# A change to a kernel

A Trainium2 kernel in raw Bass. Each change is traced through the code before it is run; then its result is given, and at the end why.

## The inputs

From the reference program:

~~~python
kernel_name = 'mk_decoder_postln_d2_seqx_r4_a55b09'
~~~

The reference program's inputs, by name, type and shape:

~~~text
x: float32 [4, 1024, 256]
ctx_1024: float32 [4, 77, 256]
L0_attn_rel_pos: float32 [1]
L0_attn_Wq: float32 [256, 256]
L0_attn_Wk: float32 [256, 256]
L0_attn_Wv: float32 [256, 256]
L0_attn_Wo: float32 [256, 256]
L0_xattn_W_out: float32 [256, 256]
L0_xattn_b_out: float32 [256]
L0_ffn_router_w: float32 [256, 64]
L0_ffn_router_b: float32 [64]
L0_ffn_w1: float32 [64, 256, 64]
L0_ffn_b1: float32 [64, 64]
L0_ffn_w2: float32 [64, 64, 256]
L0_ffn_b2: float32 [64, 256]
L0_ffn_sw1: float32 [2, 256, 512]
L0_ffn_sb1: float32 [2, 512]
L0_ffn_sw2: float32 [2, 512, 256]
L0_ffn_sb2: float32 [2, 256]
L1_attn_w_q: float32 [64, 256]
L1_attn_w_k: float32 [64, 256]
L1_attn_w_v: float32 [64, 256]
L1_attn_w_o: float32 [256, 64]
L1_attn_gate: float32 [1]
L1_attn_memory: float32 [64, 64]
L1_attn_memory_norm: float32 [64]
L1_xattn_W_q: float32 [256, 256]
L1_xattn_W_k: float32 [256, 256]
L1_xattn_W_v: float32 [256, 256]
L1_xattn_W_o: float32 [256, 256]
L1_xattn_b_o: float32 [256]
L1_ffn_router_w: float32 [8, 256]
L1_ffn_w_gate: float32 [8, 512, 256]
L1_ffn_w_up: float32 [8, 512, 256]
L1_ffn_w_down: float32 [8, 256, 512]
~~~

## The kernel

This version passes the check below. Parts that the changes do not touch are left out, as marked.

~~~python
from contextlib import ExitStack
import numpy as np
import concourse.bass as bass
from concourse import mybir
F32 = mybir.dt.float32
ALU = mybir.AluOpType
ACT = mybir.ActivationFunctionType
AX = mybir.AxisListType
P = 128
NB, SEQ, DM = 4, 1024, 256
NT = NB * SEQ
KC = DM // P
# ... lines 13 to 16 left out
RH, RD = 8, 32
MEM = 64
STEPS = SEQ // P
LN_EPS = 1e-5
CLIP = 1e-6
E0, H0, HS, ES = 64, 64, 512, 2
E1, H1, K1 = 8, 512, 2
K0 = 8
R0 = P
# ... lines 26 to 31 stand in the diff
CAP = NT + P
ROW = DM + 4
class Banks:
    def __init__(self, jobs, rings, uses):
        self.place, turn = {}, {r: 0 for r in rings}
        for job, ring in jobs:
            k = rings[ring][turn[ring] % len(rings[ring])]
            turn[ring] += 1
            self.place[job] = (k, uses.get(k, 0))
            uses[k] = uses.get(k, 0) + 1
def take(nc, sems, name):
    sems.append(nc.alloc_semaphore(name))
    return sems[-1]
class Shared:
    def __init__(self, nc, sems):
        self.full = {k: take(nc, sems, f"full{k}") for k in ("w", 0, 1, 2, 3)}
        self.free = {k: take(nc, sems, f"free{k}") for k in ("w", 0, 1, 2, 3)}
        self.uses = {}
        self.dve_step, self.pool_step = Count(take(nc, sems, "dve_step")), Count(take(nc, sems, "pool_step"))
        self.turned, self.ready = take(nc, sems, "turned"), take(nc, sems, "ready")
# ... lines 52 to 57 stand in the diff
    def __call__(self, ins):
        self.link.n += 1
# ... lines 60 to 66 stand in the diff
        for stage, ahead, part in sequence:
            if 0 <= n - ahead < STEPS:
                order.append((stage, n - ahead, part))
    return order
def drained(order):
    job = ("rank", STEPS - 2, 0)
# ... lines 73 to 78 stand in the diff
    out = []
    for job in order:
        out.append(job)
        if job in behind:
            out.append(("late", STEPS * K0 + 1 - len(behind) + behind.index(job), 0))
    return out
def bank_jobs(order):
    return [(job, "wide" if job[0] in WIDE else "narrow") for job in order if job[0] not in MARKS]
SEQUENCE0 = [
# ... lines 88 to 98 left out
SEQUENCE1 = [
    ("x1t", 2, 0), ("x1t", 2, 1), ("wout", 3, 0), ("wout", 3, 1), ("q", 2, 0), ("rank", 4, 0), ("q", 2, 1),
    ("ln2", 3, 0), ("put", 4, 0), ("lqk", 1, 0), ("mx", 2, 0), ("lv", 1, 0), ("sig", 1, 0), ("x2t", 3, 0),
    ("mx", 2, 1), ("x2t", 3, 1), ("kvt", 1, 0), ("rt", 3, 0), ("mx", 2, 2), ("tri", 1, 0), ("tri", 1, 1),
    ("mx", 2, 3), ("num", 1, 0), ("num", 1, 1), ("top", 3, 0), ("mt", 2, 0), ("up", 1, 0),
    ("sc", 2, 0), ("ct", 1, 0), ("x0t", 0, 0), ("x0t", 0, 1),
    ("sc", 2, 1), ("wo", 1, 0), ("wo", 1, 1), ("pv", 2, 0),
    ("sc", 2, 2), ("ln1", 1, 0), ("pv", 2, 1), ("sc", 2, 3), ("pv", 2, 2), ("pv", 2, 3),
# ... lines 107 to 115 stand in the diff
    E = experts
    R, K = (R0, K0) if first else (R1, K1)
    TS = NB * P
    with ExitStack() as ctx:
        def sb(name, shape, dt=F32):
            return ctx.enter_context(nc.sbuf_tensor(f"{name}_{layer}", shape, dt))
        def sem(name):
            return take(nc, sems, f"{name}_{layer}")
        wide = ctx.enter_context(nc.psum_tensor(f"wide_{layer}", [P, 4, 512], F32))
        psum = {k: ctx.enter_context(nc.psum_tensor(f"bank{k}_{layer}", [P, 512], F32)) for k in range(4)}
        psum["w"] = wide
        ident = sb("ident", [P, P])
        head_mask = sb("head_mask", [P, P // XD])
# ... lines 129 to 137 left out
        router = sb("router", [P, KC, E])
# ... lines 139 to 144 left out
        x1t = sb("x1t", [P, KC, TS])
        z2 = [sb("z2", [P, NB, DM])]
# ... lines 147 to 154 stand in the diff
        rden = sb("rden", [P, 2, KC * P])
        x2t = sb("x2t", [P, KC, TS])
# ... lines 157 to 161 left out
        before = sb("before", [P, P])
# ... lines 163 to 168 left out
        late = sb("late", [P, NB, E])
        chosen = sb("chosen", [P, NB, E])
        counts = sb("counts", [P, NB + 1, E])
# ... lines 172 to 178 stand in the diff
            scale_qk = sb("scale_qk", [P, 4, P])
            decay_s = sb("decay_s", [P, 2])
            block_mask = sb("block_mask", [P, P])
            state_mask = sb("state_mask", [P, 2, 4, RD])
# ... lines 183 to 191 stand in the diff
            ctx_rows = prob[0:CTX, 0, 0:NB * DM].rearrange("k (b n) -> k b n", b=NB)
            total = sb("total", [P, NB, 2, RD])
            state = sb("state", [P, NB, 2, 4, RD])
            ot = sb("ot", [P, KC, TS])
            x2s = sb("x2s", [P, NB, DM])
            rest = sb("rest", [P, NB, E])
            cw = sb("cw", [P, NB, E])
# ... lines 199 to 205 stand in the diff
            wk = sb("wk", [P, KC, DM])
            wv = sb("wv", [P, KC, DM])
            memory = sb("memory", [P, MEM + 1])
# ... lines 209 to 214 left out
            sig = sb("sig", [P, 2, 2, P])
# ... lines 216 to 220 left out
            den = sb("den", [P, 2, 3, 4])
# ... lines 222 to 229 stand in the diff
            placed = sb("placed", [P, NB, K1, E])
        full, free = shared.full, shared.free
        consts = sem("consts")
# ... lines 233 to 248 left out
        if first:
            cw_done = sem("cw_done")
            sent_cols = sem("sent_cols")
# ... lines 252 to 257 left out
        def filled(eng, job):
            k, use = plan.place[job]
            eng.wait_ge(full[k], use + 1)
            return psum[k]
        def emptied(eng, job):
            k, use = plan.place[job]
            eng.wait_ge(free[k], use + 1)
        def empties(ins, job):
            ins.then_inc(free[plan.place[job][0]], 1)
# ... lines 267 to 275 left out
        loads = [(ident[:], d["ident"]), (head_mask[:], d["head_mask"]), (causal[:], d["causal"]),
                 (wout[:], col(d["wout"])), (bout[:], d["bout"]), (router[:], col(d["router"])),
                 (before[:], d["before"]), (ones_sq[:], d["ones_sq"]),
                 (ctx_t, d["ctx_t"].rearrange("b (c p) n -> p b c n", p=P))]
# ... lines 280 to 296 left out
        def begin_here(eng):
            for of_before, count in over:
                eng.wait_ge(of_before, count)
        @block.sync
        def _(sp):
# ... lines 302 to 307 left out
            def load_t(i):
                span = slice(i * P, (i + 1) * P)
                if first:
                    for b in range(NB):
                        sp.dma_start(xt[:, i % 2, :, b * P:(b + 1) * P],
                                     src_t[b, :, span].rearrange("(c p) n -> p c n", p=P)).then_inc(xt_in[i % 2], 16)
# ... lines 314 to 316 left out
            for dst_ap, src_ap in loads:
                sp.dma_start(dst_ap, src_ap).then_inc(consts, 16)
# ... lines 319 to 324 left out
            for n in range(STEPS + 3):
                i = n - 2 if first else n - 3
                if first:
# ... lines 328 to 333 stand in the diff
                    prefetch(sp, 1)
                if not first and 2 <= n < STEPS:
                    filled(sp, ("x1t", n - 2, 0))
                    filled(sp, ("x1t", n - 2, 1))
# ... lines 338 to 342 left out
                if 0 <= i < STEPS:
                    span = slice(i * P, (i + 1) * P)
                    if first:
                        emptied(sp, ("x2t", i, 0))
                        emptied(sp, ("x2t", i, 1))
                        for b in range(NB):
                            at = b * SEQ + i * P
                            sp.dma_start(dst_t[:, at:at + P].rearrange("(c p) n -> p c n", p=P),
                                         x2t[:, :, b * P:(b + 1) * P]).then_inc(sent_cols, 16)
# ... lines 352 to 356 left out
                    else:
                        sp.wait_ge(x2_done, NB * (i + 1))
                        sp.dma_start(out_rows[span], x2[:, i % 2]).then_inc(sent_rows[i % 2], 16)
# ... lines 360 to 367 left out
            for k, done in enumerate(sent_rows):
                sp.wait_ge(done, 16 * len(range(k, STEPS, len(sent_rows))))
            if first:
                sp.wait_ge(sent_cols, 64 * STEPS)
# ... lines 372 to 374 left out
        def _(pool):
# ... lines 376 to 388 left out
            nc.gpsimd.memset(peak[:], 0.0).then_inc(pool_ready, 1)
# ... lines 390 to 395 left out
            pool.wait_ge(consts, 16 * len(loads))
            if first:
                for n in range(ES):
                    nc.gpsimd.tensor_tensor(b2[:], b2[:], sb2[0:E, n], ALU.add).then_inc(pool_ready, 1)
                    pool.wait_ge(pool_ready, POOL_READY - 1 + n)
            for stage, i, part_no in order:
# ... lines 402 to 420 left out
                if stage == "put" and not first:
                    pool.wait_ge(slot_done, i + 1)
                    for b in range(NB):
                        for k in range(K1):
                            pool.indirect_dma_start(
                                out=lists, out_offset=bass.IndirectOffsetOnAxis(ap=slots[:, b, i, k:k + 1], axis=0),
                                in_=x2[:, i % 2, b, :], in_offset=None).then_inc(scattered[i % 2], 16)
# ... lines 428 to 430 left out
        def _(act):
            def move(out, in_, job):
                empties(nc.scalar.activation(out, in_, ACT.Copy), job)
            begin_here(act)
            if not first:
                act.wait_ge(consts, 16 * len(loads))
                nc.scalar.activation(small[:, 0:1], gate[:], ACT.Exp, scale=-1.0).then_inc(gate_exp, 1)
# ... lines 438 to 443 stand in the diff
                if stage == "mix":
                    ps = filled(act, job)
                    move(ot[:, :, p * 2 * P:(p + 1) * 2 * P], ps[:].rearrange("p (c n) -> p c n", c=KC), job)
                if stage in ("x0t", "x1t", "x2t"):
                    out = {"x0t": xt, "x1t": x1t, "x2t": x2t}[stage]
                    ps = filled(act, job)
                    if stage == "x2t" and first and i:
                        act.wait_ge(sent_cols, 64 * i)
# ... lines 452 to 764 left out
        def _(pe):
            mm, tr = nc.tensor.matmul, nc.tensor.transpose
# ... lines 767 to 771 left out
            def fills(ins, job):
                ins.then_inc(full[plan.place[job][0]], 1)
# ... lines 774 to 778 left out
            pe.wait_ge(consts, 16 * len(loads))
            if not first:
                for b in range(NB):
# ... lines 782 to 786 left out
                    for c in range(KC):
                        ins = mm(out[0:CTX, DM:2 * DM], ctx_t[:, b, c], wv[:, c], start=c == 0, stop=c == KC - 1)
                    fills(ins, ("key", b, 0))
            pe.wait_ge(ready, READY)
            if first:
# ... lines 792 to 797 stand in the diff
# ... lines 798 to 821 left out
                if stage == "ret":
                    for a in range(4):
                        emptied(pe, ("qk", i, a))
                    for bb in range(2):
                        for g in range(2):
                            for r in range(4):
                                at = (bb * 2 + g) * P
# ... lines 829 to 1022 left out
        if first:
            put_of = [(scattered[k], 16 * NB * K0 * len(range(k, STEPS - 1, 3))) for k in range(3)]
            over = [(sent_rows[0], 16 * STEPS), (sent_cols, 64 * STEPS), (sent_place, 16 * STEPS),
                    (sent_cw, 16 * STEPS), (slot_done, STEPS), put_of[2]]
            over += [(blank[k], 16 * len(blanks(k))) for k in range(STEPS)]
# ... lines 1028 to 1042 stand in the diff
                order.append(("unit", unit[0]))
                if to_send:
                    order.append(("send", to_send.pop()))
                if unit[0] and unit[0] % UNITS == 0:
# ... lines 1047 to 1050 left out
        for _ in range(n):
# ... lines 1052 to 1057 left out
        for _ in range(n):
# ... lines 1059 to 1078 left out
    if to_send:
        order.append(("send", to_send.pop()))
    sums(STEPS * K0)
# ... lines 1082 to 1088 stand in the diff
    with ExitStack() as ctx:
        def sb(name, shape, dt=F32):
            return ctx.enter_context(nc.sbuf_tensor(f"e_{name}", shape, dt))
        def sem(name):
# ... lines 1093 to 1103 stand in the diff
        same = last_x2.rearrange("p b n -> p (b n)").rearrange("p (b k e) -> p b k e", b=2, k=K0)
        ident = sb("ident", [P, P])
        routed = sb("routed", [P, 2, NB * E0])
        slots_f = sb("slots_f", [P, NB, STEPS, K0])
        tile_no = sb("tile_no", [P, NB * K1])
        w2 = sb("w2", [P, E0, DM + 1])
        b1 = sb("b1", [P, 2, E0 // 2])
# ... lines 1111 to 1113 left out
        of_page = sb("of_page", [P, 4])
        plan_i = sb("plan_i", [1, QUADS, 4], I32)
        x = sb("x", [P, NX, 2, 2, DM])
        xt = sb("xt", [P, 2, 2, 2, KC, P])
        w1s = sb("w1s", [P, NW1, 2, 2, KC, H0])
        w2s = sb("w2s", [P, NW2, 2, DM + 1])
# ... lines 1120 to 1132 stand in the diff
        turned = shared_sems.turned
        x_in = [sem(f"x_in{n}") for n in range(NX)]
        x_full, xt_done = sem("x_full"), sem("xt_done")
        staged = sem("staged")
# ... lines 1137 to 1147 stand in the diff
        routed_in = sem("routed_in")
        stats_done, mv_done, ve_done, rstd = sem("stats_done"), sem("mv_done"), sem("ve_done"), sem("rstd")
# ... lines 1150 to 1157 stand in the diff
                loads2.append((b1[h * H0:(h + 1) * H0, q], d["b1"][q * H0:(q + 1) * H0, :]))
        PLANNED = 8
        by_step = src.rearrange("(b s) n -> s b n", b=NB)
        out_by_step = dst.rearrange("(b s) n -> s b n", b=NB)
        def begin_here(eng):
            for of_before, count in over:
                eng.wait_ge(of_before, count)
# ... lines 1165 to 1230 left out
        def late_on_pool(pool, n):
# ... lines 1232 to 1237 left out
        def late_on_vector(dve, n):
# ... lines 1239 to 1242 left out
            if n == STEPS * K0 - K0 + 4:
# ... lines 1244 to 1254 stand in the diff
                sp.dma_start(x[:, j % NX], rows_of(lists, j)).then_inc(x_in[j % NX], 16)
# ... lines 1256 to 1258 left out
            def load_rows(s):
                if s:
                    sp.wait_ge(base_sent, 16 * s)
                sp.dma_start(base, by_step[s * P:(s + 1) * P]).then_inc(base_in, 16)
            def send_base(s):
                sp.wait_ge(sy_used, s + 1)
                sp.dma_start(out_by_step[s * P:(s + 1) * P], base).then_inc(base_sent, 16)
            def load_w2(h):
# ... lines 1267 to 1280 stand in the diff
            load_route(0)
            shared = 2
            for kind, n in order:
                if kind == "quad":
                    if n == 0:
                        for of_before, count in put_before:
                            sp.wait_ge(of_before, count)
                        sp.wait_ge(put, 16 * NB * K0)
# ... lines 1289 to 1294 left out
                if kind == "weigh" and n % 6 == 0 and n:
# ... lines 1296 to 1303 stand in the diff
                    if n + 1 < STEPS:
                        load_rows(n + 1)
            store_quad(QUADS - 1)
            for n in range(NY):
                sp.wait_ge(sent[n], 16 * len(range(n, QUADS, NY)))
            sp.wait_ge(base_sent, 16 * STEPS)
        @block.gpsimd
        def _(pool):
            of_last, count = placed
            pool.wait_ge(of_last, count)
            for b in range(NB):
                for k in range(K0):
                    pool.indirect_dma_start(
                        out=lists, out_offset=bass.IndirectOffsetOnAxis(ap=last_slots[:, b, k:k + 1], axis=0),
                        in_=last_x2[:, b, :], in_offset=None).then_inc(put, 16)
# ... lines 1319 to 1327 left out
        def _(act):
            def move(out, in_):
                return nc.scalar.activation(out, in_, ACT.Copy)
            def turn_out(j):
                act.wait_ge(x_full, j + 1)
                move(xt[:, j % 2].rearrange("p h a c n -> p h (a c n)"), xp[:]).then_inc(xt_done, 1)
            def rows_out(j):
                if j >= NY:
# ... lines 1336 to 1350 stand in the diff
                    act.wait_ge(h_full, n + 1)
                    act.wait_ge(staged, 8 * (n + 1))
                    for a in range(2):
                        nc.scalar.activation(ht[:, n % 2, a], hp[:, a * R0:(a + 1) * R0], ACT.Silu,
                                             bias=w2s[:, n % NW2, a, DM:DM + 1]).then_inc(h_done, 1)
# ... lines 1356 to 1360 left out
        def _(dve):
            step = [0]
            def work(ins):
                step[0] += 1
                ins.then_inc(plan, 1)
                dve.wait_ge(plan, step[0])
            def stage(j):
                _, chosen = nc.values_load_multi_w_load_instructions(plan_i[0:1, j, :], engines=[mybir.EngineType.DVE],
# ... lines 1369 to 1382 left out
            dve.wait_ge(consts2, 16 * len(loads2))
# ... lines 1384 to 1389 left out
            work(ins)
            work(nc.vector.tensor_reduce(sums[:], passed, AX.X, ALU.add))
            work(nc.vector.tensor_copy(of_page_i[:, 0], sums[:]))
            work(nc.vector.tensor_scalar(of_page_i[:, 1], of_page_i[:, 0], E0 - 1, None, ALU.bitwise_and))
            work(nc.vector.tensor_copy(of_page[:], of_page_i[:, 1]))
            dve.wait_ge(turned, 1)
            work(nc.vector.tensor_copy(plan_i[:], hp[0:1, :].rearrange("p (g n) -> p n g", g=4)[:, 0:QUADS]))
            assert step[0] == PLANNED, step
            def begin():
                dve.wait_ge(w2_in, 32)
                nc.vector.tensor_copy(w2[:].rearrange("p (g q) n -> p q g n", q=2)[:, :, :, DM], b1[:]).then_inc(plan, 1)
                dve.wait_ge(plan, PLANNED + 1)
                dve.wait_ge(w_in, 16)
                stage(0)
            for kind, n in order:
# ... lines 1405 to 1409 left out
                if kind == "weigh":
# ... lines 1411 to 1415 left out
                    else:
                        dve.wait_ge(put, 16 * NB * K0)
# ... lines 1418 to 1426 left out
                        ins = nc.vector.tensor_reduce(weights[:, pair, s, :], same, AX.X, ALU.add)
# ... lines 1428 to 1434 stand in the diff
                                                      base[:, pair], ALU.add)
                    ins.then_inc(sy_used, 1)
# ... lines 1437 to 1441 left out
        def _(pe):
            mm, tr = nc.tensor.matmul, nc.tensor.transpose
# ... lines 1444 to 1453 left out
            def inward(j):
                pe.wait_ge(staged, 8 * j + 4)
                pe.wait_ge(xt_done, j + 1)
                if j:
                    pe.wait_ge(h_done, 2 * j)
                for a in range(2):
                    for c in range(KC):
                        for h in range(2):
                            ins = mm(hp[h * H0:(h + 1) * H0, a * R0:(a + 1) * R0], w1s[:, j % NW1, h, a, c],
                                     xt[:, j % 2, h, a, c], start=c == 0, stop=c == KC - 1)
                ins.then_inc(h_full, 1)
            def outward(j):
                pe.wait_ge(h_done, 2 * (j + 1))
                if j:
                    pe.wait_ge(y_done, j)
                for a in range(2):
                    for h in range(2):
                        lanes = slice(h * H0, (h + 1) * H0)
# ... lines 1472 to 1509 stand in the diff
                        rows_in(0)
                    if n + 1 < QUADS:
                        rows_in(n + 1)
                    inward(n)
# ... lines 1514 to 1517 left out
        kept = [(stored[s % NA], 16 * (s // NA + 1)) for s in range(STEPS)]
        over = [(sent[n], 16 * len(range(n, QUADS, NY))) for n in range(NY)] + [(base_sent, 16 * STEPS)]
        return over, kept, late_on_pool, late_on_vector
PAGES1_OF_STEP = [(NB * P * K1 * (s + 1) + E1 * (R1 - 1)) // R1 for s in range(STEPS)]
def gated_order():
    at = {}
    def put(T, item):
# ... lines 1525 to 1538 left out
    put(PAGES1, ("out", STEPS * NB - 2))
    put(PAGES1, ("out", STEPS * NB - 1))
    order = []
    for T in range(PAGES1):
        order += [("tile", T)] + at.get(T, [])
    return order + at[PAGES1]
def gated_phase(nc, sems, shared, d, wg, wu, w_in, lists, page_ends, results, slots, weights, src, dst, block, over,
                put_before):
    HC = H1 // P
    I32 = mybir.dt.int32
    NX, NY, NG, NA, NW = 3, 3, 4, 3, 3
    UNITS1 = STEPS * NB
    order = gated_order()
    with ExitStack() as ctx:
        def sb(name, shape, dt=F32):
            return ctx.enter_context(nc.sbuf_tensor(f"d_{name}", shape, dt))
        def sem(name):
            return take(nc, sems, f"d_{name}")
        def bank(name):
            return ctx.enter_context(nc.psum_tensor(f"d_{name}", [P, 512], F32))
        gp, up = [bank(f"gp{k}") for k in range(2)], [bank(f"up{k}") for k in range(2)]
        xp, hp, yp = bank("xp"), bank("hp"), [bank(f"yp{k}") for k in range(2)]
        ident = sb("ident", [P, P])
        tile_no = sb("tile_no", [P, NB * K1])
        passed = sb("passed", [P, STEPS * E1])
        sums = sb("sums", [P, 1])
        of_page_i = sb("of_page_i", [P, 2], I32)
        of_page = sb("of_page", [P, 1])
        expert_i = sb("expert_i", [1, P], I32)
        x = sb("x", [P, NX, DM])
        xt = sb("xt", [P, 2, KC, P])
# ... lines 1570 to 1580 left out
        consts, wd_in = sem("consts"), sem("wd_in")
        plan = sem("plan")
# ... lines 1583 to 1593 left out
        loads = [(ident[:], d["ident"]), (tile_no[:], d["tile_no"].rearrange("p b k -> p (b k)"))]
        PLANNED = 6
        by_step = src.rearrange("(b s) n -> s b n", b=NB)
        def begin_here(eng):
            for of_before, count in over:
                eng.wait_ge(of_before, count)
# ... lines 1600 to 1602 left out
        def _(sp):
# ... lines 1604 to 1615 left out
            for dst_ap, src_ap in loads:
                sp.dma_start(dst_ap, src_ap).then_inc(consts, 16)
# ... lines 1618 to 1624 left out
            for kind, n in order:
# ... lines 1626 to 1632 left out
                if kind == "out":
# ... lines 1634 to 1638 left out
                    sp.dma_start(dst[at:at + P, :], acc[:, s % NA, b]).then_inc(stored[s % NA], 16)
# ... lines 1640 to 1691 left out
            def work(ins):
                step[0] += 1
                ins.then_inc(plan, 1)
                dve.wait_ge(plan, step[0])
# ... lines 1696 to 1754 left out
        def _(pe):
# ... lines 1756 to 1766 left out
            def inward(T):
                pe.wait_ge(xt_done, T + 1)
                if T >= 2:
                    pe.wait_ge(h_done, T - 1)
                for n, (out, full) in enumerate(((gp, g_full), (up, u_full))):
                    pe.wait_ge(staged, 2 * T + n + 1)
                    for a in range(HC):
                        for c in range(KC):
                            ins = mm(out[T % 2][:, a * P:(a + 1) * P], ws[:, T % NW, n, c, a * P:(a + 1) * P],
                                     xt[:, T % 2, c], start=c == 0, stop=c == KC - 1)
                    ins.then_inc(full, 1)
                    if n == 0 and T + 1 < PAGES1:
                        rows_in(T + 1)
            def outward(T):
                e = expert(T)
                pe.wait_ge(h_done, T + 1)
                if T >= 2:
                    pe.wait_ge(y_done, T - 1)
                for c in range(HC):
                    ins = mm(yp[T % 2][:, 0:DM], h[:, T % 2, c * P:(c + 1) * P],
                             wd_flat[:, bass.ds(e * (HC * DM) + c * DM, DM)], start=c == 0, stop=c == HC - 1)
                ins.then_inc(y_full, 1)
            begin_here(pe)
            pe.wait_ge(consts, 16 * len(loads))
            pe.wait_ge(plan, PLANNED - 1)
            tr(hp[0:1, 0:P], of_page[:], ident[:]).then_inc(shared.turned, 1)
            rows_in(0)
            pe.wait_ge(plan, PLANNED)
# ... lines 1795 to 1801 left out
def decoder(nc, a, out):
    def scratch(name, shape):
        return nc.dram_tensor(name, shape, F32, kind="Internal").ap()
    res1, res1_t = scratch("res1", [NT, DM]), scratch("res1_t", [DM, NT])
    lists0, results0 = scratch("lists0", [ROWS0, DM]), scratch("results0", [ROWS0, DM])
    mid = scratch("mid", [NT, DM])
    route0 = scratch("route0", [STEPS, 2, P, NB * E0])
    res2 = scratch("res2", [NT, DM])
# ... lines 1810 to 1816 stand in the diff
                  wq=a["L1_wq"], wk=a["L1_wk"], wv=a["L1_wv"], wout=a["L1_wout"], bout=a["L1_bout"],
                  router=a["L1_router"])
    with ExitStack() as ctx:
        big = ctx.enter_context(nc.sbuf_tensor("big", [P, 4 * 4096], F32))
        sems = []
        w_in = ctx.enter_context(nc.semaphore("w_in"))
        page_ends0 = ctx.enter_context(nc.sbuf_tensor("page_ends0", [P, STEPS, E0], F32))
# ... lines 1824 to 1828 left out
        halves = [big[:, n * 8192:(n + 1) * 8192] for n in range(2)]
        as_cols = [t.rearrange("p (c n) -> p c n", c=KC) for t in halves]
        def load_layer0(sp, n):
            sp.dma_start(as_cols[0], a["L0_w1"].rearrange("(c p) n -> p c n", p=P)).then_inc(w_in, 16)
        def load_layer1(sp, n):
            sp.dma_start(as_cols[n], a[("L1_wg", "L1_wu")[n]].rearrange("(c p) n -> p c n", p=P)).then_inc(w_in, 16)
# ... lines 1835 to 1854 stand in the diff
def shape_constants():
    gamma = 1.0 - 2.0 ** (-5.0 - np.arange(RH))
    at = np.arange(P)
    diff = at[None, :] - at[:, None]
    table = np.where(diff >= 0, gamma[:, None, None] ** np.maximum(diff, 0), 0.0) * RD ** -0.5
    return {
        "ident": np.eye(P),
# ... lines 1862 to 1873 left out
        "tile_no": np.broadcast_to(np.arange(ROWS1), (P, ROWS1)),
# ... lines 1875 to 1913 left out
~~~

## The check

Each version is built for the chip and then run in the instruction-level simulator with its race detector on. The run must end, and the outputs must be finite and agree with the reference within bounds. A version can fail by a data race, a semaphore race, a deadlock, NaN or inf, wrong values, a read of memory that it has not written, or a refusal by the build. The simulator fills memory that was never written with NaN and refuses most reads of bytes that still belong to an earlier tile. The race detector takes semaphore waits and drains, with what follows from them, as order. Queue order serves between TensorE's matmuls and transposes, except in the row-tile case below; on another engine it does not order a compute instruction's write after an earlier compute instruction's read, whatever the distance. It also counts as data races, when nothing orders them, two engines on one PSUM bank and 32-partition quadrant, reads included; two matmuls from different row tiles of one tiling mode into one bank and quadrant; and two Pool instructions in which different Q7 cores both read or both write the same 16 partitions, the cores being counted from each operand's start partition. A wait on an engine's compute instruction covers its earlier compute instructions. Most reads of SBUF or PSUM bytes last written under another tensor's name are refused, padding included.

## Change 1, to the kernel above

~~~diff
--- before.py
+++ after.py
@@ -26,6 +26,8 @@
 QUADS0 = -(-(NT * K0 // R0 + E0 - 1) // 4)
 ROWS0 = 4 * QUADS0 * R0
 CLEAR = 16
+UNITS = ES * HS // P
+TOTAL = STEPS * UNITS
 R1 = P
 PAGES1 = (NT * K1 + E1 * (R1 - 1)) // R1
 ROWS1 = NT * K1 // P + E1
@@ -52,6 +54,50 @@
 class Count:
     def __init__(self, sem):
         self.sem, self.n = sem, 0
+class SharedExperts:
+    def __init__(self, nc, ctx, sems):
+        def sb(name, shape):
+            return ctx.enter_context(nc.sbuf_tensor(f"shared_{name}", shape, F32))
+        self.sw2, self.sw1 = sb("sw2", [P, UNITS, DM]), sb("sw1", [P, KC, ES * HS])
+        self.sx, self.sh, self.sb1 = sb("sx", [P, 2, KC, NB * P]), sb("sh", [P, 2, NB * P]), sb("sb1", [P, UNITS])
+        self.sw1_in, self.sw2_in, self.sb1_in = (take(nc, sems, f"shared_{n}_in") for n in ("sw1", "sw2", "sb1"))
+        self.sx_in = [take(nc, sems, f"shared_sx_in{k}") for k in range(2)]
+        self.full, self.done = take(nc, sems, "shared_full"), take(nc, sems, "shared_done")
+        self.out_full = take(nc, sems, "shared_out_full")
+    def load_rows(self, sp, src_t, s):
+        for b in range(NB):
+            at = b * SEQ + s * P
+            sp.dma_start(self.sx[:, s % 2, :, b * P:(b + 1) * P],
+                         src_t[:, at:at + P].rearrange("(c p) n -> p c n", p=P)).then_inc(self.sx_in[s % 2], 16)
+    def inward(self, nc, pe, n, sp_h):
+        s, u = n // UNITS, n % UNITS
+        if n == 0:
+            pe.wait_ge(self.sw1_in, 16 * ES)
+        if u == 0:
+            pe.wait_ge(self.sx_in[s % 2], 64 * (s // 2 + 1))
+        if n:
+            pe.wait_ge(self.done, n)
+        for c in range(KC):
+            ins = nc.tensor.matmul(sp_h, self.sw1[:, c, u * P:(u + 1) * P], self.sx[:, s % 2, c], start=c == 0,
+                                   stop=c == KC - 1)
+        ins.then_inc(self.full, 1)
+    def activate(self, nc, act, n, sp_h):
+        if n == 0:
+            act.wait_ge(self.sb1_in, 16)
+        act.wait_ge(self.full, n + 1)
+        nc.scalar.activation(self.sh[:, n % 2], sp_h, ACT.Silu, bias=self.sb1[:, n % UNITS:n % UNITS + 1])\
+            .then_inc(self.done, 1)
+    def outward(self, nc, pe, n, sp_y):
+        u = n % UNITS
+        if n == 0:
+            pe.wait_ge(self.sw2_in, 16)
+        pe.wait_ge(self.done, n + 1)
+        for b in range(NB):
+            ins = nc.tensor.matmul(sp_y[b // 2][:, b % 2 * DM:(b % 2 + 1) * DM], self.sh[:, n % 2, b * P:(b + 1) * P],
+                                   self.sw2[:, u], start=u == 0 and b % 2 == 0, stop=u == UNITS - 1,
+                                   skip_group_check=True)
+        if u == UNITS - 1:
+            ins.then_inc(self.out_full, 1)
 class Step:
     def __init__(self, eng, link):
         self.eng, self.link = eng, link
@@ -60,7 +106,7 @@
         ins.then_inc(self.link.sem, 1)
         self.eng.wait_ge(self.link.sem, self.link.n)
 WIDE = ("ret", "mx", "sc")
-MARKS = ("ln1", "ln2", "top", "put", "sig", "late")
+MARKS = ("ln1", "ln2", "top", "put", "sig", "late", "unit")
 def steady(sequence):
     order = []
     for n in range(STEPS + max(ahead for _, ahead, _ in sequence)):
@@ -73,6 +119,17 @@
     order = [j for j in order if j != job]
     order.insert(order.index(("wout", STEPS - 1, 1)) + 1, job)
     return order
+def with_units(order):
+    behind = {("rank", STEPS - 2, 0): 2, ("x2t", STEPS - 1, 1): 1, ("rt", STEPS - 1, 0): 2, ("cwt", STEPS - 1, 0): 1,
+              ("b2", STEPS - 1, 1): 2}
+    out, unit = [], 0
+    for job in order:
+        out.append(job)
+        for _ in range(behind.get(job, 0)):
+            out.append(("unit", unit, 0))
+            unit += 1
+    assert unit == UNITS
+    return out
 def with_late(order):
     behind = [("x0t", 0, 1), ("sig", 0, 0), ("tri", 0, 1), ("num", 0, 1), ("ct", 0, 0), ("wo", 0, 1), ("q", 0, 1),
               ("mx", 0, 1), ("mx", 0, 3)]
@@ -107,9 +164,9 @@
 ]
 def attention_phase(nc, sems, shared, layer, d, src, src_t, dst, dst_t, experts, prefetch, lists, slots, weights, page_ends,
                     spare=None, route=None, block=None,
-                    over=(), kept=(), late_on_pool=None, late_on_vector=None):
+                    over=(), kept=(), late_on_pool=None, late_on_vector=None, units=None):
     first = layer == 0
-    order = drained(steady(SEQUENCE0)) if first else with_late(steady(SEQUENCE1))
+    order = with_units(drained(steady(SEQUENCE0))) if first else with_late(steady(SEQUENCE1))
     prep_jobs = [] if first else [(("key", b, 0), "narrow") for b in range(NB)]
     plan = Banks(prep_jobs + bank_jobs(order), {"wide": ["w"], "narrow": [0, 1, 2, 3]}, shared.uses)
     score_scale = 1.0 if first else float(XD) ** -0.5
@@ -147,8 +204,11 @@
         stats = sb("stats", [P, 2, NB, 6])
         mv = sb("mv", [P, 2, NB, 2])
         rs = sb("rs", [P, 2, 4, NB])
-        peak = sb("peak", [P, NB, P])
-        peak_t = sb("peak_t", [P, TS])
+        if first:
+            peak, peak_t = units.sh[:, 0].rearrange("p (b n) -> p b n", b=NB), units.sh[:, 1]
+        else:
+            peak = sb("peak", [P, NB, P])
+            peak_t = sb("peak_t", [P, TS])
         pt = sb("pt", [P, 2, XH * P])
         ctx_t = pt[:, 0, 0:NB * KC * CTX].rearrange("p (b c k) -> p b c k", b=NB, c=KC)
         att_t = sb("att_t", [P, KC, TS])
@@ -172,7 +232,7 @@
         place = sb("place", [P, NB, E])
         slot = sb("slot", [P, NB, K])
         if first:
-            xt = sb("xt", [P, 2, KC, TS])
+            xt = units.sw2[:].rearrange("p (k c n) m -> p k c (n m)", k=2, c=KC)
             wqk = sb("wqk", [P, KC, 2 * DM])
             wv = sb("wv", [P, KC, DM])
             wo = sb("wo", [P, KC, DM])
@@ -183,9 +243,8 @@
             router_b = sb("router_b", [P, E])
             b2 = sb("b2", [E, DM])
             sb2 = sb("sb2", [P, 2, DM])
-            qk = sb("qk", [P, 4, TS])
-            v = sb("v", [P, NB, DM])
-            kr = sb("kr", [P, NB, DM])
+            qk = units.sw1[:].rearrange("p c (a n) -> p (c a) n", a=2)
+            v, kr = (units.sx[:, k].rearrange("p c (b n) -> p (c b) n", b=2) for k in range(2))
             prob = spare[:, 0:4096].rearrange("p (h n) -> p h n", h=2)
             z2 = [spare[:, n:n + 1024].rearrange("p (b n) -> p b n", b=NB) for n in (7168, 6144)] + z2
             zero = sb("zero", [P, DM])
@@ -199,7 +258,7 @@
             cwt = sb("cwt", [E, TS])
             qt = x1t
         else:
-            xt = sb("xt", [P, KC, TS])
+            xt, qt = (units.sw2[:].rearrange("p (k c n) m -> p k c (n m)", k=2, c=KC)[:, k] for k in range(2))
             wlin = sb("wlin", [P, KC, 3, MEM])
             wo = sb("wo", [P, DM])
             wq = sb("wq", [P, KC, DM])
@@ -222,8 +281,7 @@
             part = sb("part", [P, 2, 2, 2, MEM])
             comb = sb("comb", [P, NB, MEM])
             combt = sb("combt", [P, 2 * P])
-            qt = sb("qt", [P, KC, TS])
-            x2 = sb("x2", [P, 2, NB, DM])
+            x2 = units.sw1[:].rearrange("p k (b n) -> p k b n", b=NB)
             top_u = sb("top_u", [P, NB, 8], mybir.dt.uint32)
             top_i = sb("top_i", [P, NB * K1])
             hot = sb("hot", [P, NB, K1, E])
@@ -328,6 +386,18 @@
                     for k, at in clearing(n):
                         sp.dma_start(lists[at * CLEAR * R0:(at + 1) * CLEAR * R0, :].rearrange("(p t) n -> p t n", p=P),
                                      zero[:].unsqueeze(1).broadcast_to([P, CLEAR * R0 // P, DM])).then_inc(blank[k], 16)
+                if first and n == 1:
+                    sp.dma_start(units.sb1[:], d["sb1"]).then_inc(units.sb1_in, 16)
+                if first and n == STEPS:
+                    filled(sp, ("v", STEPS - 1, 1))
+                    sp.dma_start(units.sw2[:], d["sw2"].rearrange("e (c p) n -> p (e c) n", p=P)).then_inc(units.sw2_in, 16)
+                    filled(sp, ("up", STEPS - 1, 0))
+                    for e in range(ES):
+                        sp.dma_start(units.sw1[:, :, e * HS:(e + 1) * HS],
+                                     d["sw1"][e].rearrange("(c p) n -> p c n", p=P)).then_inc(units.sw1_in, 16)
+                    sp.wait_ge(sent_cols, 64 * 2)
+                    for k in range(2):
+                        units.load_rows(sp, dst_t, k)
                 if not first and n == 4:
                     for of_rows, count in kept[-3:]:
                         sp.wait_ge(of_rows, count)
@@ -438,6 +508,8 @@
             for job in order:
                 stage, i, p = job
                 pair = slice(2 * p, 2 * p + 2)
+                if stage == "unit":
+                    units.activate(nc, act, i, wide[:, 0])
                 if stage in ("v", "kt"):
                     ps = filled(act, job)
                     move((v if stage == "v" else kr)[:, pair], ps[:].rearrange("p (b n) -> p b n", b=2), job)
@@ -792,6 +864,12 @@
                 pe.wait_ge(state_done, 1)
             for job in order:
                 stage, i, p = job
+                if stage == "unit":
+                    if i == 0:
+                        emptied(pe, ("sc", STEPS - 1, NB - 1))
+                    units.inward(nc, pe, i, wide[:, 0])
+                    if i:
+                        units.outward(nc, pe, i - 1, [wide[:, 1], wide[:, 2]])
                 if stage in MARKS:
                     continue
                 if stage in ("tri", "num") or (stage == "wo" and not first):
@@ -1028,15 +1106,14 @@
             return over, put_of[:2], (slot_done, STEPS)
         return ([(sent_rows[k], 16 * len(range(k, STEPS, 2))) for k in range(2)] + [(slot_done, STEPS)],
                 [(scattered[k], 16 * NB * K1 * len(range(k, STEPS, 2))) for k in range(2)])
-UNITS = ES * HS // P
-TOTAL = STEPS * UNITS
 PAGES_OF_STEP = [(NB * P * K0 * (s + 1)) // R0 + E0 - 1 for s in range(STEPS)]
 LATE = STEPS * K0 - 11
 AHEAD = 3
-FIRST_UNITS = 18
+FIRST_UNITS = 12
+PLAN_BEHIND = UNITS + 4
 def feed_order():
     begun = -(-PAGES_OF_STEP[0] // 4)
-    order, unit, eighth, weigh, to_send = [], [0], [0], [0], []
+    order, unit, eighth, weigh, to_send = [], [UNITS], [0], [0], []
     def units(n):
         for _ in range(n):
             if unit[0] <= TOTAL:
@@ -1082,7 +1159,7 @@
     return [job for job in order if job[0] not in ("sum", "norm") or job < (job[0], LATE // K0 if job[0] == "norm" else LATE)]
 def feed_phase(nc, sems, shared_sems, d, w1, w_in, lists, page_ends, results, slots, weights, last_x2, last_slots, src, src_t, dst,
                spare, route, block, over, put_before, placed,
-               sums_memory):
+               sums_memory, experts):
     I32 = mybir.dt.int32
     QUADS, NX, NW1, NW2, NY, NG, NA = QUADS0, 3, 2, 3, 2, 4, 2
     order = feed_order()
@@ -1093,11 +1170,11 @@
             return take(nc, sems, f"e_{name}")
         def bank(name):
             return ctx.enter_context(nc.psum_tensor(f"e_{name}", [P, 512], F32))
-        xp = ctx.enter_context(nc.psum_tensor("e_xp", [P, 2, 512], F32))
-        hp = bank("hp")
-        yp = ctx.enter_context(nc.psum_tensor("e_yp", [P, 2, 512], F32))
         sp_h = bank("sp_h")
         sp_y = [bank(f"sp_y{k}") for k in range(2)]
+        hp = bank("hp")
+        xp = ctx.enter_context(nc.psum_tensor("e_xp", [P, 2, 512], F32))
+        yp = ctx.enter_context(nc.psum_tensor("e_yp", [P, 2, 512], F32))
         picked = spare[:, 0:NG * NB * DM].rearrange("p (g b n) -> p g b n", g=NG, b=NB)
         acc = [spare[:, n:n + NB * DM].rearrange("p (b n) -> p b n", b=NB) for n in (5120, 7168)]
         base = spare[:, 4096:5120].rearrange("p (b n) -> p b n", b=NB)
@@ -1120,13 +1197,8 @@
         ht = sb("ht", [P, 2, 2, R0])
         y = sb("y", [P, NY, 2, 2, DM])
         passed = y[:].rearrange("p a b c n -> p (a b c n)")[:, 0:4 * STEPS * E0].rearrange("p (g n) -> p g n", g=4)
-        sw1 = sb("sw1", [P, KC, ES * HS])
-        sw2 = sb("sw2", [P, UNITS, DM])
-        sb1 = sb("sb1", [P, UNITS])
-        sx = sb("sx", [P, 2, KC, NB * P])
-        sh = sb("sh", [P, 2, NB * P])
         half, eps, stats, mv = sums_memory
-        consts, consts2 = sem("consts"), sem("consts2")
+        consts2 = sem("consts2")
         w2_in = sem("w2_in")
         put = sem("put")
         plan = sem("plan")
@@ -1137,11 +1209,9 @@
         h_full, h_done = sem("h_full"), sem("h_done")
         y_full, y_done = sem("y_full"), sem("y_done")
         sent = [sem(f"sent{n}") for n in range(NY)]
-        sx_in = [sem(f"sx_in{k}") for k in range(2)]
         base_in, base_sent = sem("base_in"), sem("base_sent")
         acc_in = [sem(f"acc_in{k}") for k in range(NA)]
-        sh_full, sh_done = sem("sh_full"), sem("sh_done")
-        sy_full, sy_used = sem("sy_full"), sem("sy_used")
+        sy_used = sem("sy_used")
         got = [sem(f"got{g}") for g in range(NG)]
         summed = sem("summed")
         weighed = sem("weighed")
@@ -1150,8 +1220,6 @@
         out_done = sem("out_done")
         stored = [sem(f"stored{k}") for k in range(NA)]
         ready = shared_sems.ready
-        loads = [(sw1[:, :, e * HS:(e + 1) * HS], d["sw1"][e].rearrange("(c p) n -> p c n", p=P)) for e in range(ES)]
-        loads += [(sw2[:], d["sw2"].rearrange("e (c p) n -> p (e c) n", p=P)), (sb1[:], d["sb1"])]
         loads2 = [(ident[:], d["ident"]), (tile_no[:], d["tile_no"].rearrange("p b k -> p (b k)"))]
         for h in range(2):
             for q in range(2):
@@ -1244,11 +1312,6 @@
                 norm(dve, STEPS - 2)
         @block.sync
         def _(sp):
-            def load_shared(s):
-                for b in range(NB):
-                    at = b * SEQ + s * P
-                    sp.dma_start(sx[:, s % 2, :, b * P:(b + 1) * P],
-                                 src_t[:, at:at + P].rearrange("(c p) n -> p c n", p=P)).then_inc(sx_in[s % 2], 16)
             def load_quad(j):
                 if j >= NX:
                     sp.wait_ge(x_full, j - NX + 1)
@@ -1267,14 +1330,10 @@
                 sp.dma_start(w2[h * H0:(h + 1) * H0, :, 0:DM], d["w2"].rearrange("(e p) n -> p e n", p=H0))\
                     .then_inc(w2_in, 16)
             begin_here(sp)
-            load_shared(0)
-            for a, b in loads:
-                sp.dma_start(a, b).then_inc(consts, 16)
             for a, b in loads2:
                 sp.dma_start(a, b).then_inc(consts2, 16)
+            load_rows(0)
             load_w2(0)
-            load_shared(1)
-            load_rows(0)
             load_w2(1)
             def load_route(s):
                 sp.dma_start(routed[:], route[s].rearrange("a p n -> p a n")).then_inc(routed_in, 16)
@@ -1296,8 +1355,8 @@
                     sp.wait_ge(weighed, n - 1)
                     load_route(n // 6)
                 if kind == "unit" and n and n % UNITS == 0 and shared < STEPS:
-                    sp.wait_ge(sh_full, n)
-                    load_shared(shared)
+                    sp.wait_ge(experts.full, n)
+                    experts.load_rows(sp, src_t, shared)
                     shared += 1
                 if kind == "send":
                     send_base(n)
@@ -1336,15 +1395,12 @@
                     act.wait_ge(sent[j % NY], 16 * (j // NY))
                 act.wait_ge(y_full, j + 1)
                 move(y[:, j % NY].rearrange("p h a n -> p h (a n)"), yp[:]).then_inc(y_done, 1)
-            begin_here(act)
-            act.wait_ge(consts, 16 * len(loads))
             for kind, n in order:
                 if kind == "unit" and n < TOTAL:
-                    act.wait_ge(sh_full, n + 1)
-                    nc.scalar.activation(sh[:, n % 2], sp_h[:], ACT.Silu, bias=sb1[:, n % UNITS:n % UNITS + 1])\
-                        .then_inc(sh_done, 1)
+                    experts.activate(nc, act, n, sp_h[:])
                 if kind == "quad":
                     if n == 0:
+                        begin_here(act)
                         turn_out(0)
                     if n + 1 < QUADS:
                         turn_out(n + 1)
@@ -1428,7 +1484,7 @@
                     ins.then_inc(weighed, 1)
                 if kind == "base":
                     dve.wait_ge(base_in, 16 * (n + 1))
-                    dve.wait_ge(sy_full, n + 1)
+                    dve.wait_ge(experts.out_full, n + 1)
                     for k in range(2):
                         pair = slice(2 * k, 2 * k + 2)
                         ins = nc.vector.tensor_tensor(base[:, pair], sp_y[k][:].rearrange("p (b n) -> p b n", b=2),
@@ -1472,38 +1528,20 @@
                         ins = mm(yp[:, h, a * DM:(a + 1) * DM], ht[lanes, j % 2, a], w2s[lanes, j % NW2, a, 0:DM],
                                  start=True, stop=True)
                 ins.then_inc(y_full, 1)
-            def shared_in(n):
-                s, u = n // UNITS, n % UNITS
-                if u == 0:
-                    pe.wait_ge(sx_in[s % 2], 64 * (s // 2 + 1))
-                if n:
-                    pe.wait_ge(sh_done, n)
-                for c in range(KC):
-                    ins = mm(sp_h[:], sw1[:, c, u * P:(u + 1) * P], sx[:, s % 2, c], start=c == 0, stop=c == KC - 1)
-                ins.then_inc(sh_full, 1)
-            def shared_out(n):
-                s, u = n // UNITS, n % UNITS
-                pe.wait_ge(sh_done, n + 1)
-                if u == 0 and s:
-                    pe.wait_ge(sy_used, s)
-                for b in range(NB):
-                    ins = mm(sp_y[b // 2][:, b % 2 * DM:(b % 2 + 1) * DM], sh[:, n % 2, b * P:(b + 1) * P], sw2[:, u],
-                             start=u == 0 and b % 2 == 0, stop=u == UNITS - 1, skip_group_check=True)
-                if u == UNITS - 1:
-                    ins.then_inc(sy_full, 1)
-            begin_here(pe)
-            pe.wait_ge(consts2, 16 * len(loads2))
-            pe.wait_ge(plan, PLANNED - 1)
-            for g in range(4):
-                ins = tr(hp[0:1, g * P:(g + 1) * P], of_page[:, g:g + 1], ident[:])
-            ins.then_inc(turned, 1)
-            pe.wait_ge(consts, 16 * len(loads))
             for kind, n in order:
                 if kind == "unit":
                     if n < TOTAL:
-                        shared_in(n)
-                    if n:
-                        shared_out(n - 1)
+                        experts.inward(nc, pe, n, sp_h[:])
+                    if n % UNITS == 1 and n > UNITS:
+                        pe.wait_ge(sy_used, n // UNITS)
+                    experts.outward(nc, pe, n - 1, [t[:] for t in sp_y])
+                    if n == PLAN_BEHIND:
+                        begin_here(pe)
+                        pe.wait_ge(consts2, 16 * len(loads2))
+                        pe.wait_ge(plan, PLANNED - 1)
+                        for g in range(4):
+                            ins = tr(hp[0:1, g * P:(g + 1) * P], of_page[:, g:g + 1], ident[:])
+                        ins.then_inc(turned, 1)
                 if kind == "quad":
                     if n == 0:
                         pe.wait_ge(plan, PLANNED)
@@ -1810,7 +1848,8 @@
     layer0 = {k: a[k] for k in ("ident", "head_mask", "causal", "ctx_t", "ctx", "decay_q", "decay_s", "block_mask", "before",
                                 "ones_sq")}
     layer0.update(wq=a["L0_wq"], wk=a["L0_wk"], wv=a["L0_wv"], wo=a["L0_wo"], wout=a["L0_wout"], bout=a["L0_bout"],
-                  router=a["L0_router"], router_b=a["L0_router_b"], b2=a["L0_b2"], sb2=a["L0_sb2"])
+                  router=a["L0_router"], router_b=a["L0_router_b"], b2=a["L0_b2"], sb2=a["L0_sb2"],
+                  sw1=a["L0_sw1"], sw2=a["L0_sw2"], sb1=a["L0_sb1"])
     layer1 = {k: a[k] for k in ("ident", "head_mask", "ctx_t", "causal", "iota", "before", "ones_sq")}
     layer1.update(wq1=a["L1_mq"], wk1=a["L1_mk"], wv1=a["L1_mv"], wo1=a["L1_mo"], gate=a["L1_gate"],
                   memory=a["L1_memory"], mem_norm=a["L1_norm"], mem_norm_rows=a["L1_norm_rows"],
@@ -1835,20 +1874,20 @@
         sums_memory = [ctx.enter_context(nc.sbuf_tensor(f"sums_{name}", shape, F32)) for name, shape in (
             ("half", [P, NB]), ("eps", [P, NB]), ("stats", [P, NB, 6]), ("mv", [P, 2, NB, 4]))]
         shared = Shared(nc, sems)
+        experts = SharedExperts(nc, ctx, sems)
         with nc.Block() as block:
             over, put_before, placed = attention_phase(
                 nc, sems, shared, 0, layer0, a["x"], a["x_t"], res1, res1_t, E0, load_layer0, lists0, slots0, weights0, page_ends0,
-                halves[1], route0, block)
+                halves[1], route0, block, units=experts)
             last_x2 = halves[1][:, 6144:7168].rearrange("p (b n) -> p b n", b=NB)
             over, kept, late_on_pool, late_on_vector = feed_phase(
-                nc, sems, shared, dict(w2=a["L0_w2"], b1=a["L0_b1"], ident=a["ident"], tile_no=a["dest"], sw1=a["L0_sw1"],
-                                      sw2=a["L0_sw2"], sb1=a["L0_sb1"]), as_cols[0], w_in, lists0, page_ends0, results0,
+                nc, sems, shared, dict(w2=a["L0_w2"], b1=a["L0_b1"], ident=a["ident"], tile_no=a["dest"]), as_cols[0], w_in, lists0, page_ends0, results0,
                        slots0, weights0, last_x2, slots0[:, :, STEPS - 1], res1, res1_t, mid, halves[1], route0,
-                       block, over, put_before, placed, sums_memory)
+                       block, over, put_before, placed, sums_memory, experts)
             over, put_before = attention_phase(
                 nc, sems, shared, 1, layer1, mid.rearrange("(b s) n -> b s n", b=NB), None, res2, None, E1, load_layer1,
                         lists0, slots1, weights1, page_ends1, block=block, over=over, kept=kept,
-                            late_on_pool=late_on_pool, late_on_vector=late_on_vector)
+                            late_on_pool=late_on_pool, late_on_vector=late_on_vector, units=experts)
             gated_phase(nc, sems, shared, dict(wd=a["L1_wd"], ident=a["ident"], tile_no=a["dest"]), as_cols[0], as_cols[1], w_in,
                         lists0, page_ends1, results0, slots1, weights1, res2, out,
                         block, over, put_before)
~~~

### Trace

1. Inventory, in diff order.
- `UNITS` = 2·512/128 = 8 and `TOTAL` = 64 move up.
- `SharedExperts` is new: SBUF `sw2`, `sw1`, `sx`, `sh`, `sb1`, their load semaphores, and `full`, `done`, `out_full`.
- `MARKS` gains `unit`. `with_units` inserts eight unit marks in the layer 0 order.
- Layer 0 `peak`/`peak_t`, `xt`, `qk`, `v` and `kr` become views of `sh`, `sw2`, `sw1` and `sx`. Layer 1 `xt`, `qt` and `x2` become views too.
- SP loads `sb1` at n=1, and `sw2`, `sw1` and two row sets at n=8.
- ACT and PE run units 0..7 on `wide[:, 0..2]`.
- Feed: `FIRST_UNITS` 18→12, `PLAN_BEHIND` = 12, and the unit counter starts at 8.
- The feed PSUM allocation order changes to sp_h, sp_y, hp, xp, yp.
- Feed loads of the shared weights go, and `load_rows(0)` moves ahead of `load_w2(0)`.
- ACT `begin_here` moves to quad 0. PE `begin_here` and the four plan transposes move behind unit 12. The `sy_used` wait moves to the unit branch.
- `decoder` passes `experts` through.

2. `with_units`: 2+1+2+1+2 = 8, so `assert unit == UNITS` holds if the named jobs exist. `bank_jobs` drops marks, and PE reaches `continue` on `MARKS`, so bank turns do not shift.

3. View shapes. `sw2` is [P,8,256]; "(k c n) m" with k=c=2 gives n=2 and 512 columns, which is `TS`. `sw1` is [P,2,1024] and gives `qk` [P,4,512]. `sx[:, k]` is [P,2,512] and gives [P,4,256] for `v` and `kr`. `sh[:, 0]` has 512 columns, giving `peak` [P,4,128]. All merges are uniform steps. Each view keeps its parent's name, so SBUF names agree.

4. Space. Layer 0 removes 2+2+8+8+4+4 = 28 KiB, and the experts add 8+8+8+4 = 28 KiB plus 32 bytes. Layer 1 grows by 12 KiB net and the gated phase by 28 KiB, since the experts stay live. Their totals cannot be formed from the printed lines.

5. Does the `sw2` DMA overwrite `xt` too early? SP waits `filled(sp, ("v", STEPS - 1, 1))`, a PE completion that covers earlier PE reads. `sw1` and `sx` wait for `("up", STEPS - 1, 0)`. Whether `kt` or a later `ret` follows these lies in the omitted `SEQUENCE0`, so nothing can be charged there.

6. Can `sp.wait_ge(sent_cols, 64 * 2)` be met by later stores? ACT waits `sent_cols` ≥ 64·i before writing `x2t` for i, and SP sends i only after `emptied` for x2t i. Send 2 therefore starts after 128 has been reached. The Trainium skill's DMA page says only the full count means the data landed; this chain supplies the full count.

7. Unit semaphores. Unit 0 waits `sw1_in` 32 (two DMAs), `sx_in[0]` 64 (four DMAs), and `emptied` for the last `sc`, which frees `wide`. ACT waits `full` 1 and `sb1_in` 16, then raises `done` to 1. Unit 1: PE waits `done` 1, writes bank 0, then `outward(0)` waits `sw2_in` 16 and `done` 1. Unit 7 raises `full` to 8, and ACT raises `done` to 8. Bank 0 is never read by ACT while PE writes it. The overwrite of `peak` by unit 0 follows PE's `full`, hence PE's earlier reads.

8. PSUM across phases. `wide` occupies banks 0..3 if the first tensors start at bank 0; feed `sp_h` and `sp_y` then land on 0, 1, 2. The sum for step 0 begins under `wide` (units 0..6), and `outward(7)` adds under `e_sp_y`. The Trainium skill's PSUM page says the written bits belong to physical PSUM and aliasing tensors share them, so the add works numerically. Every byte is then last written under `e_sp_y` before the DVE read.

9. SP in feed: at ("unit", 8) it waits `experts.full` ≥ 8, already reachable, and loads step 2 into `sx[:, 0]`. For n=16 it waits 16. PE's wait for s=2 is 64·2 = 128. Consistent.

10. PE in feed, run by hand. n=8: `inward(8)` waits `sx_in[1]` 64 and `done` 8. `n % UNITS == 1` is false. `outward(7)` runs and raises `out_full` to 1. n=9: `inward(9)` runs, then 9 % 8 = 1 and 9 > 8, so `pe.wait_ge(sy_used, n // UNITS)` asks for 1. Only after n=9, 10, 11 and 12 comes `if n == PLAN_BEHIND:`, with the transposes and `ins.then_inc(turned, 1)`.

11. Who raises `sy_used`? Only the DVE `base` branch: after `experts.out_full` and `base_in` it adds into `base`, then `ins.then_inc(sy_used, 1)`. `out_full` is 1 by step 10, and SP's `load_rows(0)` supplies `base_in`. The open question is whether DVE can reach ("base", 0).

12. DVE program order in feed: wait `consts2`, the plan `work` calls, `dve.wait_ge(turned, 1)`, copy `plan_i` from `hp`, `assert step[0] == PLANNED, step`, define `begin`, and only then `for kind, n in order:`. The `base` branch sits inside that loop. The `turned` wait is unconditional and stands ahead of the loop, and no hunk moves it.

13. Could `turned` already be 1? In feed the printed increment is PE's behind unit 12; the other printed one is in the gated phase, later on PE. Could a unit be skipped so that 12 precedes 9? `order.append(("unit", unit[0]))` starts from 8 and counts upward, and 12 is past 9. Could a wait on `sy_used` be met from elsewhere? It is a fresh `sem("sy_used")`, raised once per base.

14. The cycle is closed: PE at unit 9 waits for `sy_used` 1; DVE must pass `turned` 1 to reach base 0; `turned` needs PE past unit 12. Before the change PE issued the transposes before its unit loop, so `turned` never depended on `sy_used`. `PLAN_BEHIND = UNITS + 4` places them beyond the first `sy_used` wait.

15. Remaining places. ACT without `begin_here` only reads bank 0 and `sb1` and writes `sh` until quad 0, where it waits. `hp` is written after `begin_here(pe)`. Neither matters once PE has stopped at unit 9.

16. Weighing. The PE–DVE cycle is present on every schedule. Possible earlier trouble is the cross-name accumulation of step 8 or reuse order in the omitted `SEQUENCE0`, neither shown to be a fault. The forecast is that the run stops with PE on `sy_used` and DVE on `turned`.

Verdict before the run: it deadlocks (chance of passing: 4 in 100).

### Result

The version read memory that it had not written, or went out of bounds.

~~~text
RuntimeError: Attempt to read data for psum tensor e_sp_y0 (id: 7) accessed memory that's potentially conflicting with
  - wide_0 (line 181, 
~~~

## Trying a fix

Step 8 found the hand-over but took it as harmless. Units 0 to 6 accumulate step 0 in `wide[:, 1]`, under `wide_0`; `outward(7)`, run in feed, adds to it as `e_sp_y0` (id 7), a read of another name's bytes. The message is cut after line 181. The deadlock of step 14 stands behind it.

~~~diff
--- before.py
+++ after.py
@@ -65,4 +65,6 @@
         self.full, self.done = take(nc, sems, "shared_full"), take(nc, sems, "shared_done")
         self.out_full = take(nc, sems, "shared_out_full")
+        self.banks = ExitStack()
+        self.wide = self.banks.enter_context(nc.psum_tensor("shared_wide", [P, 4, 512], F32))
     def load_rows(self, sp, src_t, s):
         for b in range(NB):
@@ -179,5 +181,5 @@
         def sem(name):
             return take(nc, sems, f"{name}_{layer}")
-        wide = ctx.enter_context(nc.psum_tensor(f"wide_{layer}", [P, 4, 512], F32))
+        wide = units.wide if first else ctx.enter_context(nc.psum_tensor(f"wide_{layer}", [P, 4, 512], F32))
         psum = {k: ctx.enter_context(nc.psum_tensor(f"bank{k}_{layer}", [P, 512], F32)) for k in range(4)}
         psum["w"] = wide
@@ -1111,5 +1113,5 @@
 AHEAD = 3
 FIRST_UNITS = 12
-PLAN_BEHIND = UNITS + 4
+PLAN_BEHIND = UNITS
 def feed_order():
     begun = -(-PAGES_OF_STEP[0] // 4)
@@ -1171,7 +1173,6 @@
         def bank(name):
             return ctx.enter_context(nc.psum_tensor(f"e_{name}", [P, 512], F32))
-        sp_h = bank("sp_h")
-        sp_y = [bank(f"sp_y{k}") for k in range(2)]
-        hp = bank("hp")
+        sp_h, hp = experts.wide[:, 0], experts.wide[:, 3]
+        sp_y = [experts.wide[:, k] for k in (1, 2)]
         xp = ctx.enter_context(nc.psum_tensor("e_xp", [P, 2, 512], F32))
         yp = ctx.enter_context(nc.psum_tensor("e_yp", [P, 2, 512], F32))
@@ -1885,4 +1886,5 @@
                        slots0, weights0, last_x2, slots0[:, :, STEPS - 1], res1, res1_t, mid, halves[1], route0,
                        block, over, put_before, placed, sums_memory, experts)
+            experts.banks.close()
             over, put_before = attention_phase(
                 nc, sems, shared, 1, layer1, mid.rearrange("(b s) n -> b s n", b=NB), None, res2, None, E1, load_layer1,
~~~

One PSUM tensor now carries the sums from layer 0 through feed, so unit 7 and the DVE read meet their own name. Feed holds 4 + 2 + 2 = 8 banks, and the close frees four before layer 1. `PLAN_BEHIND` of 8 raises `turned` before unit 9 asks for `sy_used`. Risks are a wait hidden in the left-out feed order, indexing of the PSUM views, and a reuse race that the early stop hid. A pass is more likely than not. Chance of passing: 72 in 100.

The patched version passed the check.

The run confirms that the patched version passes, though it was not run on a chip. One tensor removes the read under a new name, which only quiets the check if the banks fall as step 8 places them. `PLAN_BEHIND = UNITS` breaks the PE–DVE cycle, which is a real fault. Neither edit was run alone. Given up are units 9 to 12 ahead of `begin_here(pe)`. Moving `dve.wait_ge(turned, 1)`, the `plan_i` copy and the assert after it to the start of `begin()` might keep them, but only if the call of `begin()`, which is left out, comes after base 0.

## Why change 1 failed

The stated check decides: most reads of bytes last written under another tensor's name are refused, this one among them, and a matmul with a false `start` reads its output where the written bits are set, as units 0 to 6 left them here. Before the change all eight units of a step ran in feed under one name. If the banks fall as step 8 places them, only the checker objects to the name fault: the Trainium skill's PSUM page says that aliasing tensors share the written bits, which belong to physical PSUM. The cycle would stop a chip too.

The trace in hindsight. Step 8 reached the place and closed it wrongly. It said "the add works numerically. Every byte is then last written under `e_sp_y` before the DVE read", taking the DVE as the first reader. The add is itself the first read. Step 10's "`outward(7)` runs and raises `out_full` to 1" rests on the same mistake: under this check that call is refused.

Step 16 then ranked the faults wrongly. `outward(7)` is issued at n=8, before PE meets `sy_used` at n=9, so the refusal comes first.

The cycle of steps 10 to 14 does follow from the lines of the failing version, but no run reached it.

To carry over. When an accumulation group is split across two phases, check that its later `start=False` matmuls use the same PSUM tensor as its first: under this check an accumulating matmul reads its output, so a new name on the same bank is refused even where the chip would add correctly.
